# Four-layer graph network with masked attention over 32 graphs of 512 nodes

A Trainium2 kernel in Tile, and a series of changes to it. Each change is traced through the code, then its result is given.

The kernel handles graphs in 16 pairs, with `NT` = 4 node blocks, `D` = 64, `H` = 8 heads and `HID` = 128. The generator `front` runs the message-passing layers and `ln_relu` for pair `p + 1`, one segment per `next`, while the loop over `k` feeds the attention units of pairs `p` and `p - 1` to `tick`. Each unit passes through `operands`, `scores` and `weighted` in three successive ticks, and `weighted` ends in `finish`. The Tensor engine does matmuls and transposes into eight one-bank PSUM slots, the Vector, Scalar and GpSimd engines do the rest, and semaphores derived from each tile's reads and writes order the engines against each other. A tile's slot goes to a later tile of the same tag only after all accesses to the earlier one.

## The inputs

The reference program's inputs, by name, type and shape:

~~~text
x: float32 [32, 512, 64]
adj: float32 [512, 512]
L0_gnn_intervention_value: float32 [1, 64]
L0_gnn_W1: float32 [64, 128]
L0_gnn_b1: float32 [64]
L0_gnn_W2: float32 [64, 64]
L0_gnn_b2: float32 [64]
L1_gnn_net_params: float32 [8192]
L2_gnn_Wh: float32 [8, 64, 128]
L2_gnn_bh: float32 [8, 128]
L2_gnn_W_out: float32 [1024, 64]
L2_gnn_b_out: float32 [64]
L3_gnn_weight: float32 [64, 64]
L3_gnn_a: float32 [128, 1]
L3_gnn_bias: float32 [64]
~~~

## The kernel

This version passes the check below.

~~~python
from contextlib import ExitStack
import concourse.bass as bass
import concourse.tile as tile
from concourse import mybir
from concourse.masks import make_identity
from concourse._compat import with_exitstack
F32 = mybir.dt.float32
AF = mybir.ActivationFunctionType
ALU = mybir.AluOpType
AX = mybir.AxisListType
P = 128
NEG_INF = -1e16
LN_EPS = 1e-5
FMAX = 3.4028234663852886e38
@with_exitstack
def gnn_stack_kernel(
    ctx: ExitStack,
    tc: tile.TileContext,
    x: bass.AP,
    adj: bass.AP,
    iv: bass.AP,
    W1: bass.AP,
    b1: bass.AP,
    W2: bass.AP,
    b2: bass.AP,
    net_params: bass.AP,
    Wh: bass.AP,
    bh: bass.AP,
    W_out: bass.AP,
    b_out: bass.AP,
    w3: bass.AP,
    a3: bass.AP,
    bias3: bass.AP,
    out: bass.AP,
):
    nc = tc.nc
    B, N, D = x.shape
    NT = N // P
    NPAIR = B // 2
    H, _, HID = Wh.shape
    STEPS = 3
    LAYERS = 2
    R = tuple(slice(j * D, (j + 1) * D) for j in range(2))
    def blk(t):
        return slice(t * P, (t + 1) * P)
    const = ctx.enter_context(tc.tile_pool(name="const", bufs=1))
    xp = ctx.enter_context(tc.tile_pool(name="xp", bufs=3))
    lp = ctx.enter_context(tc.tile_pool(name="lp", bufs=2))
    hp = ctx.enter_context(tc.tile_pool(name="hp", bufs=4))
    ap_ = ctx.enter_context(tc.tile_pool(name="ap", bufs=3))
    up = ctx.enter_context(tc.tile_pool(name="up", bufs=2))
    cp = ctx.enter_context(tc.tile_pool(name="cp", bufs=2))
    st = ctx.enter_context(tc.tile_pool(name="st", bufs=6))
    ps_s = ctx.enter_context(tc.tile_pool(name="ps_s", bufs=3, space=bass.MemoryType.PSUM))
    ps_t = ctx.enter_context(tc.tile_pool(name="ps_t", bufs=2, space=bass.MemoryType.PSUM))
    ps_o = ctx.enter_context(tc.tile_pool(name="ps_o", bufs=1, space=bass.MemoryType.PSUM))
    ps_m = ctx.enter_context(tc.tile_pool(name="ps_m", bufs=2, space=bass.MemoryType.PSUM))
    def mm_ps():
        return ps_m.tile([P, N], F32, tag="mm", name="mm")
    def load_x(p):
        xt = xp.tile([P, NT, 2, D], F32, tag="x0", name="xt")
        for j in range(2):
            nc.sync.dma_start(
                out=xt[:, :, j, :], in_=x[2 * p + j].rearrange("(t q) d -> q t d", q=P)
            )
        return xt
    A = const.tile([P, NT, N], F32, name="A")
    nc.sync.dma_start(out=A, in_=adj.rearrange("(t q) m -> q t m", q=P))
    xts = {0: load_x(0), 1: load_x(1)}
    ident = const.tile([P, P], F32, name="ident")
    make_identity(nc, ident)
    mhalf = const.tile([P, NT * 2], F32, name="mhalf")
    nc.gpsimd.memset(mhalf, -0.5)
    ones = const.tile([P, P], F32, name="ones")
    nc.gpsimd.memset(ones, 1.0)
    ivt = const.tile([1, 2, D], F32, name="ivt")
    W1n = const.tile([P, 2, P], F32, name="W1n")
    W2n = const.tile([P, P], F32, name="W2n")
    NP = const.tile([P, LAYERS, P], F32, name="NP")
    nc.gpsimd.memset(W1n, 0.0)
    nc.gpsimd.memset(W2n, 0.0)
    nc.gpsimd.memset(NP, 0.0)
    Wh_sb = const.tile([P, H, HID], F32, name="Wh_sb")
    Wo_sb = const.tile([P, H, D], F32, name="Wo_sb")
    w3_sb = const.tile([P, D], F32, name="w3_sb")
    a1_sb = const.tile([D, 1], F32, name="a1_sb")
    a2_sb = const.tile([D, 1], F32, name="a2_sb")
    NB = H + 4
    rows = const.tile([NB, P], F32, name="rows")
    b2bc = const.tile([P, 1, 2, D], F32, name="b2bc")
    for j in range(2):
        r = R[j]
        nc.scalar.dma_start(out=ivt[:, j, :], in_=iv)
        for k in range(2):
            nc.scalar.dma_start(out=W1n[r, k, r], in_=W1[:, k * D : (k + 1) * D])
        nc.scalar.dma_start(out=W2n[r, r], in_=W2)
        nc.scalar.dma_start(out=b2bc[:, 0, j, :], in_=b2.partition_broadcast(P))
        for k, b in enumerate((b1, b2, b_out, bias3)):
            nc.scalar.dma_start(out=rows[H + k : H + k + 1, r], in_=b.rearrange("(o d) -> o d", o=1))
        nc.sync.dma_start(
            out=NP[r, :, r], in_=net_params.rearrange("(l f g) -> f l g", l=LAYERS, f=D)
        )
        nc.sync.dma_start(out=Wh_sb[r], in_=Wh.rearrange("h c d -> c h d"))
        nc.scalar.dma_start(out=w3_sb[r], in_=w3)
    nc.scalar.dma_start(out=rows[0:H, :], in_=bh)
    nc.sync.dma_start(out=Wo_sb, in_=W_out.rearrange("(h d) o -> d h o", d=HID))
    nc.scalar.dma_start(out=a1_sb, in_=a3[0:D, :])
    nc.scalar.dma_start(out=a2_sb, in_=a3[D : 2 * D, :])
    AT = const.tile([P, NT, N], F32, name="AT")
    for s in range(NT):
        pt = mm_ps()
        for t in range(NT):
            nc.tensor.transpose(pt[:, blk(t)], A[:, t, blk(s)], ident)
        nc.vector.tensor_copy(AT[:, s, :], pt)
    W1T = const.tile([P, 2, P], F32, name="W1T")
    W2T = const.tile([P, P], F32, name="W2T")
    cols = const.tile([P, NB], F32, name="cols")
    pt = mm_ps()
    nc.tensor.transpose(pt[:, 0:P], W1n[:, 0, :], ident)
    nc.tensor.transpose(pt[:, P : 2 * P], W1n[:, 1, :], ident)
    nc.tensor.transpose(pt[:, 2 * P : 3 * P], W2n, ident)
    nc.tensor.transpose(pt[:, 3 * P : 3 * P + NB], rows, ident[:NB, :NB])
    nc.vector.tensor_copy(W1T.rearrange("p k d -> p (k d)"), pt[:, 0 : 2 * P])
    nc.vector.tensor_copy(W2T, pt[:, 2 * P : 3 * P])
    nc.vector.tensor_copy(cols, pt[:, 3 * P : 3 * P + NB])
    b1c, b2c, boc, b3c = (cols[:, H + k : H + k + 1] for k in range(4))
    A3 = const.tile([P, NT, N], F32, name="A3")
    nc.gpsimd.tensor_copy(A3, A)
    for t in range(NT):
        nc.gpsimd.affine_select(
            out=A3[:, t, blk(t)],
            in_=A[:, t, blk(t)],
            pattern=[[-1, P]],
            compare_op=ALU.not_equal,
            fill=1.0,
            base=0,
            channel_multiplier=1,
        )
    a2rep = const.tile([D, P], F32, name="a2rep")
    nc.vector.tensor_scalar(a2rep, ones[0:D, :], a2_sb, None, ALU.mult)
    def ln_relu(xt, tag):
        G = NT * 2
        xf = xt.rearrange("p t j d -> p (t j) d")
        mu = st.tile([P, G], F32, tag="mu", name="mu")
        nc.vector.tensor_reduce(mu, xf, AX.X, ALU.add)
        nmu = st.tile([P, G], F32, tag="nmu", name="nmu")
        nc.vector.tensor_scalar(nmu, mu, -1.0 / D, None, ALU.mult)
        xc = lp.tile([P, G, D], F32, tag="xc", bufs=1, name="xc")
        nc.vector.tensor_tensor(xc, xf, nmu.unsqueeze(2).to_broadcast([P, G, D]), ALU.add)
        sq = lp.tile([P, G, D], F32, tag="sq", bufs=1, name="sq")
        nc.gpsimd.tensor_tensor(sq, xc, xc, ALU.mult)
        v = st.tile([P, G], F32, tag="v", name="v")
        nc.vector.tensor_reduce(v, sq, AX.X, ALU.add)
        ve = st.tile([P, G], F32, tag="ve", name="ve")
        nc.vector.tensor_scalar(ve, v, 1.0 / D, LN_EPS, ALU.mult, ALU.add)
        r = st.tile([P, G], F32, tag="r", name="r")
        nc.gpsimd.tensor_tensor(r, ve, mhalf, ALU.pow)
        z = lp.tile([P, NT, 2, D], F32, tag=tag, name="z")
        nc.vector.scalar_tensor_tensor(
            z.rearrange("p t j d -> p (t j) d"),
            xc,
            0.0,
            r.unsqueeze(2).to_broadcast([P, G, D]),
            ALU.max,
            ALU.mult,
        )
        return z
    def leaky(o, y, slope):
        nc.vector.scalar_tensor_tensor(o, y, slope, y, ALU.mult, ALU.max)
    def transposed(z, tag):
        pt = mm_ps()
        for t in range(NT):
            nc.tensor.transpose(pt[:, blk(t)], z[:, t].rearrange("p j d -> p (j d)"), ident)
        zT = lp.tile([P, N], F32, tag=tag, name="zT")
        nc.scalar.copy(zT, pt)
        return zT
    def aggregated(v, tag):
        pe = mm_ps()
        for m in range(NT):
            nc.tensor.matmul(
                pe,
                lhsT=v[:, m].rearrange("p j d -> p (j d)"),
                rhs=AT[:, m, :],
                start=(m == 0),
                stop=(m == NT - 1),
            )
        e = lp.tile([P, N], F32, tag=tag, bufs=1, name="e")
        nc.scalar.copy(e, pe)
        return e
    def by_nodes(hT, w):
        pv = mm_ps()
        for t in range(NT):
            nc.tensor.matmul(pv[:, blk(t)], lhsT=hT[:, blk(t)], rhs=w, start=True, stop=True)
        return pv.rearrange("p (t j d) -> p t j d", t=NT, j=2)
    b2all = b2bc.to_broadcast([P, NT, 2, D])
    def front(p, state):
        xt = xts.pop(p)
        if p + 2 < NPAIR:
            xts[p + 2] = load_x(p + 2)
        v = ln_relu(xt, "z")
        nc.vector.tensor_copy(v[0:1, 0], ivt)
        yield
        vT = transposed(v, "vT")
        for step in range(STEPS):
            eT = aggregated(v, "eT")
            yield
            ph = mm_ps()
            nc.tensor.matmul(ph, lhsT=W1T[:, 0, :], rhs=vT, start=True, stop=False)
            nc.tensor.matmul(ph, lhsT=W1T[:, 1, :], rhs=eT, start=False, stop=True)
            hT = lp.tile([P, N], F32, tag="hT0", bufs=1, name="hT0")
            nc.scalar.activation(hT, ph, AF.Relu, bias=b1c)
            yield
            pv = by_nodes(hT, W2T)
            v = lp.tile([P, NT, 2, D], F32, tag="v", name="v")
            for j in range(2):
                nc.vector.tensor_tensor(v[:, :, j], pv[:, :, j], b2all[:, :, j], ALU.add)
            if step < STEPS - 1:
                pT = mm_ps()
                nc.tensor.matmul(pT, lhsT=W2T, rhs=hT, start=True, stop=True)
                vT = lp.tile([P, N], F32, tag="vT", name="vT")
                nc.scalar.activation(vT, pT, AF.Identity, bias=b2c)
            yield
        x1 = xp.tile([P, NT, 2, D], F32, tag="x1", bufs=1, name="x1")
        nc.vector.tensor_tensor(x1, xt, v, ALU.add)
        z = ln_relu(x1, "z")
        yield
        for i in range(LAYERS):
            eT = aggregated(z, "eT")
            yield
            pv = by_nodes(eT, NP[:, i, :])
            if i < LAYERS - 1:
                z = lp.tile([P, NT, 2, D], F32, tag="z", name="z")
                nc.vector.tensor_scalar(z, pv, 0.0, None, ALU.max)
            else:
                x2 = xp.tile([P, NT, 2, D], F32, tag="x2", bufs=2, name="x2")
                nc.vector.scalar_tensor_tensor(x2, pv, 0.0, x1, ALU.max, ALU.add)
            yield
        z = ln_relu(x2, "z")
        yield
        state[p] = {"x2": x2, "zT": transposed(z, "zT2"), "cat": {}}
    class Unit:
        def operands(self):
            raise NotImplementedError
        def scores(self):
            hT = self.hT
            sm = ap_.tile([P, NT, N], F32, tag="sm", name="sm")
            for t in range(NT):
                ps = ps_s.tile([P, N], F32, tag="s", name="s")
                nc.tensor.matmul(ps, lhsT=hT[:, blk(t)], rhs=hT, start=True, stop=True)
                nc.vector.tensor_tensor(sm[:, t, :], ps, A[:, t, :], ALU.mult)
            u = up.tile([P, NT, N], F32, tag="u", name="u")
            nc.vector.tensor_scalar(u, sm, 0.0, NEG_INF, ALU.is_equal, ALU.mult)
            nmx = st.tile([P, NT], F32, tag="nmx", name="nmx")
            for t in range(NT):
                nc.vector.tensor_tensor_reduce(
                    sm[:, t, :], sm[:, t, :], u[:, t, :], -1.0, FMAX, ALU.add, ALU.min, nmx[:, t : t + 1]
                )
            self.softmax(sm, nmx, -1.0)
        def softmax(self, sm, nmx, sign):
            ssum = st.tile([P, NT], F32, tag="ssum", name="ssum")
            for t in range(NT):
                nc.scalar.activation(
                    sm[:, t, :],
                    sm[:, t, :],
                    AF.Exp,
                    bias=nmx[:, t : t + 1],
                    scale=sign,
                    accum_out=ssum[:, t : t + 1],
                )
            rs = st.tile([P, NT], F32, tag="rs", name="rs")
            nc.vector.reciprocal(rs, ssum)
            for t in range(NT):
                nc.gpsimd.tensor_scalar(
                    sm[:, t, :], sm[:, t, :], rs[:, t : t + 1], 1.0, ALU.mult, ALU.mult
                )
            self.prob = sm
        def weighted(self):
            width = self.hn.shape[-1]
            po = ps_o.tile([P, N], F32, tag="o", name="o")
            pts = []
            for m in range(NT):
                pt = ps_t.tile([P, N], F32, tag="pt", name="pt")
                for t in range(NT):
                    nc.tensor.transpose(pt[:, blk(t)], self.prob[:, t, blk(m)], ident)
                pT = hp.tile([P, N], F32, tag="pT", name="pT")
                nc.scalar.copy(pT, pt)
                pts.append(pT)
                if m > 0:
                    self._av(po, width, m - 1, pts[m - 1])
            self._av(po, width, NT - 1, pts[-1])
            self.finish(po[:width, :])
        def _av(self, po, width, m, pT):
            nc.tensor.matmul(
                po[:width, :], lhsT=self.hn[:, m, :], rhs=pT, start=(m == 0), stop=(m == NT - 1)
            )
    class Head(Unit):
        def __init__(self, p, j, h):
            self.p, self.j, self.h = p, j, h
        def operands(self):
            s, r = state[self.p], R[self.j]
            ph = mm_ps()
            nc.tensor.matmul(ph, lhsT=Wh_sb[r, self.h, :], rhs=s["zT"][r, :], start=True, stop=True)
            self.hT = hp.tile([HID, N], F32, tag="hT", bufs=3, name="hT")
            nc.scalar.copy(self.hT, ph)
            pn = mm_ps()
            for t in range(NT):
                nc.tensor.matmul(
                    pn[:, blk(t)], lhsT=s["zT"][r, blk(t)], rhs=Wh_sb[r, self.h, :], start=True, stop=True
                )
            self.hn = hp.tile([P, NT, HID], F32, tag="hn", name="hn")
            nc.vector.tensor_copy(self.hn.rearrange("p t d -> p (t d)"), pn)
        def finish(self, po):
            cat = state[self.p]["cat"]
            if self.h == 0:
                cat[self.j] = cp.tile([P, H, N], F32, tag="cat", name="cat")
            y = hp.tile([HID, N], F32, tag="y", name="y", bufs=2)
            nc.scalar.activation(y, po, AF.Identity, bias=cols[:, self.h : self.h + 1])
            leaky(cat[self.j][:, self.h, :], y, 0.01)
    class Narrow(Unit):
        def nodes(self):
            pn = mm_ps()
            for t in range(NT):
                nc.tensor.transpose(pn[:, t * D : (t + 1) * D], self.hT[:, blk(t)], ident[:D, :D])
            self.hn = hp.tile([P, NT, D], F32, tag="hn2", name="hn2", bufs=3)
            nc.vector.tensor_copy(self.hn.rearrange("p t d -> p (t d)"), pn[:, : NT * D])
        def residual(self, po, bias, xin, xout, slope=None):
            yT = hp.tile([D, N], F32, tag="yT", name="yT", bufs=2)
            nc.scalar.activation(yT, po, AF.Identity, bias=bias[:D])
            if slope is not None:
                leaky(yT, yT, slope)
            pn = mm_ps()
            for t in range(NT):
                nc.tensor.transpose(pn[:, t * D : (t + 1) * D], yT[:, blk(t)], ident[:D, :D])
            nc.vector.tensor_tensor(
                xout, pn[:, : NT * D].rearrange("p (t d) -> p t d", t=NT), xin, ALU.add
            )
    class Out(Narrow):
        def __init__(self, p, j):
            self.p, self.j = p, j
        def operands(self):
            cat = state[self.p]["cat"].pop(self.j)
            ph = mm_ps()
            for h in range(H):
                nc.tensor.matmul(
                    ph[:D, :], lhsT=Wo_sb[:, h, :], rhs=cat[:, h, :], start=(h == 0), stop=(h == H - 1)
                )
            self.hT = hp.tile([D, N], F32, tag="hT2", name="hT2", bufs=3)
            nc.scalar.copy(self.hT, ph[:D, :])
            self.nodes()
        def finish(self, po):
            s = state[self.p]
            if self.j == 0:
                s["x3"] = xp.tile([P, NT, 2, D], F32, tag="x3", bufs=2, name="x3")
            self.residual(po, boc, s["x2"][:, :, self.j, :], s["x3"][:, :, self.j, :], 0.01)
            if self.j == 1:
                s["zT"] = transposed(ln_relu(s["x3"], "z"), "zT3")
    class Last(Narrow):
        def __init__(self, p, j):
            self.p, self.j = p, j
        def operands(self):
            s, r = state[self.p], R[self.j]
            ph = mm_ps()
            nc.tensor.matmul(ph[:D, :], lhsT=w3_sb[r, :], rhs=s["zT"][r, :], start=True, stop=True)
            self.hT = hp.tile([D, N], F32, tag="hT2", name="hT2", bufs=3)
            nc.scalar.copy(self.hT, ph[:D, :])
            self.nodes()
            pe = mm_ps()
            for t in range(NT):
                nc.tensor.matmul(pe[:, t : t + 1], lhsT=self.hT[:, blk(t)], rhs=a1_sb, start=True, stop=True)
            self.src = st.tile([P, NT], F32, tag="src", name="src")
            nc.vector.tensor_copy(self.src, pe[:, :NT])
        def scores(self):
            pd = ps_s.tile([P, N], F32, tag="s", name="pd")
            nc.tensor.matmul(pd, lhsT=a2rep, rhs=self.hT, start=True, stop=True)
            sm = ap_.tile([P, NT, N], F32, tag="sm", name="sm")
            mx = st.tile([P, NT], F32, tag="mx", name="mx")
            for t in range(NT):
                nc.scalar.activation(sm[:, t, :], pd, AF.Identity, bias=self.src[:, t : t + 1])
                leaky(sm[:, t, :], sm[:, t, :], 0.2)
                nc.vector.tensor_tensor_reduce(
                    sm[:, t, :], sm[:, t, :], A3[:, t, :], 1.0, -FMAX, ALU.mult, ALU.max, mx[:, t : t + 1]
                )
            nmx = st.tile([P, NT], F32, tag="nmx", name="nmx")
            nc.vector.tensor_scalar(nmx, mx, -1.0, None, ALU.mult)
            self.softmax(sm, nmx, 1.0)
        def finish(self, po):
            s, b = state[self.p], 2 * self.p + self.j
            xo = xp.tile([P, NT, D], F32, tag="xo", name="xo")
            self.residual(po, b3c, s["x3"][:, :, self.j, :], xo)
            nc.sync.dma_start(out=out[b].rearrange("(t q) d -> q t d", q=P), in_=xo)
            if self.j == 1:
                del state[self.p]
    state = {}
    for _ in front(0, state):
        pass
    pending = [None, None]
    def tick(unit):
        if unit is not None:
            unit.operands()
        if pending[1] is not None:
            pending[1].scores()
        if pending[0] is not None:
            pending[0].weighted()
        pending[:] = [pending[1], unit]
    for p in range(NPAIR + 1):
        steps = front(p + 1, state) if p + 1 < NPAIR else iter(())
        for k in range(2 * H):
            if p < NPAIR:
                tick(Head(p, k // H, k % H))
                for _ in range(1 + k % 2):
                    next(steps, None)
            elif k in (0, 6, 13):
                tick(None)
                tick(None)
            if p < NPAIR and k == 12:
                tick(Out(p, 0))
            if p > 0 and k == 4:
                tick(Out(p - 1, 1))
            if p > 0 and k in (11, 12):
                tick(Last(p - 1, k - 11))
        for _ in steps:
            pass
_INS = [
    "x",
    "adj",
    "L0_gnn_intervention_value",
    "L0_gnn_W1",
    "L0_gnn_b1",
    "L0_gnn_W2",
    "L0_gnn_b2",
    "L1_gnn_net_params",
    "L2_gnn_Wh",
    "L2_gnn_bh",
    "L2_gnn_W_out",
    "L2_gnn_b_out",
    "L3_gnn_weight",
    "L3_gnn_a",
    "L3_gnn_bias",
]
_OUTS = [((32, 512, 64), "float32")]
def kernel(**inputs):
    import numpy as _np
    import concourse.bacc as _bacc
    import concourse.tile as _tile
    from concourse import mybir as _mybir
    from concourse.bass_utils import run_bass_kernel_spmd as _run
    nc = _bacc.Bacc("TRN2", target_bir_lowering=False, num_devices=1)
    arrays, args = {}, []
    for name in _INS:
        a = _np.ascontiguousarray(inputs[name])
        arrays[f"in_{name}_dram"] = a
        args.append(nc.dram_tensor(f"in_{name}_dram", a.shape, _mybir.dt.from_np(a.dtype), kind="ExternalInput").ap())
    for i, (shape, dtype) in enumerate(_OUTS):
        dt = _mybir.dt.from_np(_np.dtype(dtype))
        args.append(nc.dram_tensor(f"out_{i}_dram", shape, dt, kind="ExternalOutput").ap())
    with _tile.TileContext(nc) as tc:
        gnn_stack_kernel(tc, *args)
    r = _run(nc, [arrays], core_ids=[0])
    got = tuple(r.results[0][f"out_{i}_dram"] for i in range(len(_OUTS)))
    return got[0]
~~~

## The check

Each version is built for the chip and then run in the instruction-level simulator with its race detector on. The run must end, and the outputs must be finite and agree with the reference within bounds. A version can fail by a data race (a PSUM bank conflict among them), a semaphore race, a deadlock, NaN or inf, wrong values, a read of memory that it has not written, or a refusal by the build. The simulator fills memory that was never written with NaN and refuses most reads of bytes that still belong to an earlier tile. Tile gives a tile its slot at its first write; tiles of one tag take their slots in the order in which the code first writes them, while other ready work may be reordered; a deadlock over slots is found when the kernel is built.

## Change 1, to the kernel above

~~~diff
--- before.py
+++ after.py
@@ -49,7 +49,7 @@
     hp = ctx.enter_context(tc.tile_pool(name="hp", bufs=4))
     ap_ = ctx.enter_context(tc.tile_pool(name="ap", bufs=3))
     up = ctx.enter_context(tc.tile_pool(name="up", bufs=2))
-    cp = ctx.enter_context(tc.tile_pool(name="cp", bufs=2))
+    cp = ctx.enter_context(tc.tile_pool(name="cp", bufs=3))
     st = ctx.enter_context(tc.tile_pool(name="st", bufs=6))
     ps_s = ctx.enter_context(tc.tile_pool(name="ps_s", bufs=3, space=bass.MemoryType.PSUM))
     ps_t = ctx.enter_context(tc.tile_pool(name="ps_t", bufs=2, space=bass.MemoryType.PSUM))
~~~

The change raises the `cp` pool from two slots to three, so that three `cat` tiles of shape `[P, H, N]` can hold slots at once. Two things are to be checked: whether all the SBUF pools together fit in one partition with three slots for `cat`, and whether each `cat` slot is written again only after `Out.operands` has read its earlier tile.

The six pools declared above `cp` are placed before it. The Trainium skill's page on SBUF leaves about 208 KiB usable per partition. `const` takes 24 KiB for `A`, `AT` and `A3` plus 13.4 KiB for the rest. `xp` takes 6 + 2 + 4 + 4 + 3 = 19 KiB. `lp` takes 28 KiB, and `hp` takes 8 + 6 + 8 + 4 + 3 + 4 + 6 = 39 KiB. Three `sm` tiles make `ap` 24 KiB, and two `u` tiles make `up` 16 KiB. The sum is 163.4 KiB, so less than 45 KiB is free.

A `cat` tile `[P, H, N]` needs 8 * 512 * 4 bytes, or 16 KiB. Three slots need 48 KiB, so `cp` does not fit, and `st` is not yet counted.

`cat` tiles are first written at `k` = 2 and `k` = 10 of a round. `Out.operands` reads the first at `k == 12` and the second at `k == 4` of the next round. Every tile is read before the third tile after it is written, so reuse is in order. The build stops at `cp` for lack of space.

Verdict: the build refuses it.

Result: the version was refused by the build.

~~~text
ValueError: Not enough space for pool "cp" with 48 kb per partition, max_allocated=0 in MemoryType.SB. There was 44.4375 kb per partition left
  Pool allocated at kernel.py:52
  line 457, in kernel: gnn_stack_kernel(tc, *args)
~~~

## Change 2, to the kernel above

~~~diff
--- before.py
+++ after.py
@@ -153,8 +153,16 @@
         nc.vector.tensor_reduce(v, sq, AX.X, ALU.add)
         ve = st.tile([P, G], F32, tag="ve", name="ve")
         nc.vector.tensor_scalar(ve, v, 1.0 / D, LN_EPS, ALU.mult, ALU.add)
+        r0 = st.tile([P, G], F32, tag="r0", name="r0")
+        nc.gpsimd.tensor_tensor(r0, ve, mhalf, ALU.pow)
+        q = st.tile([P, G], F32, tag="q", name="q")
+        nc.vector.tensor_tensor(q, r0, ve, ALU.mult)
+        q2 = st.tile([P, G], F32, tag="q2", name="q2")
+        nc.vector.tensor_tensor(q2, q, r0, ALU.mult)
+        q3 = st.tile([P, G], F32, tag="q3", name="q3")
+        nc.vector.tensor_scalar(q3, q2, -0.5, 1.5, ALU.mult, ALU.add)
         r = st.tile([P, G], F32, tag="r", name="r")
-        nc.gpsimd.tensor_tensor(r, ve, mhalf, ALU.pow)
+        nc.vector.tensor_tensor(r, r0, q3, ALU.mult)
         z = lp.tile([P, NT, 2, D], F32, tag=tag, name="z")
         nc.vector.scalar_tensor_tensor(
             z.rearrange("p t j d -> p (t j) d"),
@@ -207,7 +215,7 @@
             ph = mm_ps()
             nc.tensor.matmul(ph, lhsT=W1T[:, 0, :], rhs=vT, start=True, stop=False)
             nc.tensor.matmul(ph, lhsT=W1T[:, 1, :], rhs=eT, start=False, stop=True)
-            hT = lp.tile([P, N], F32, tag="hT0", bufs=1, name="hT0")
+            hT = lp.tile([P, N], F32, tag="hT0", name="hT0")
             nc.scalar.activation(hT, ph, AF.Relu, bias=b1c)
             yield
             pv = by_nodes(hT, W2T)
@@ -220,7 +228,7 @@
                 vT = lp.tile([P, N], F32, tag="vT", name="vT")
                 nc.scalar.activation(vT, pT, AF.Identity, bias=b2c)
             yield
-        x1 = xp.tile([P, NT, 2, D], F32, tag="x1", bufs=1, name="x1")
+        x1 = xp.tile([P, NT, 2, D], F32, tag="x1", name="x1")
         nc.vector.tensor_tensor(x1, xt, v, ALU.add)
         z = ln_relu(x1, "z")
         yield
@@ -232,7 +240,7 @@
                 z = lp.tile([P, NT, 2, D], F32, tag="z", name="z")
                 nc.vector.tensor_scalar(z, pv, 0.0, None, ALU.max)
             else:
-                x2 = xp.tile([P, NT, 2, D], F32, tag="x2", bufs=2, name="x2")
+                x2 = xp.tile([P, NT, 2, D], F32, tag="x2", name="x2")
                 nc.vector.scalar_tensor_tensor(x2, pv, 0.0, x1, ALU.max, ALU.add)
             yield
         z = ln_relu(x2, "z")
~~~

The change refines the reciprocal square root in `ln_relu` through `r0`, `q`, `q2` and `q3`, and gives `hT0`, `x1` and `x2` their pools' default slot counts. Two things are to be checked: whether `r` equals `r0 * (1.5 - 0.5 * ve * r0 * r0)` with every operand written before it is read, and whether the pools with these slot counts fit in an SBUF partition.

`r0` is `ve` raised to `mhalf`, which is filled with -0.5, on GpSimd. On the Vector engine `q` is `r0 * ve`, `q2` is `q * r0`, `q3` is `q2 * -0.5 + 1.5` and `r` is `r0 * q3`. Expanded, `r` is `r0 * (1.5 - 0.5 * ve * r0 * r0)`, a Newton step on the inverse root. The Trainium skill's page on VectorE says the pipeline flush does not make a same-engine read-after-write safe. Each value here is a separate tile whose write is tracked, so each read waits for it by semaphore. All readers stand in the same call, and each tag has six slots, so no wait points forward.

`x0`, `x1` and `x2` have three 2 KiB slots, `x3` two, and `xo` three of 1 KiB, so `xp` is 25 KiB. `lp` is three single tiles, 6 KiB, plus six double ones, 24 KiB. With `const` 37.4, `hp` 39, `ap` 24, `up` 16 and `cp` 32, the sum is 203.4 KiB. `st` has fourteen tags of six 32-byte slots, 2.6 KiB. The total of 206.0 KiB is within 208 KiB.

Verdict: it passes the check.

Result: the version passed the check.

## Change 3, on top of change 2

~~~diff
--- before.py
+++ after.py
@@ -145,9 +145,9 @@
         nc.vector.tensor_reduce(mu, xf, AX.X, ALU.add)
         nmu = st.tile([P, G], F32, tag="nmu", name="nmu")
         nc.vector.tensor_scalar(nmu, mu, -1.0 / D, None, ALU.mult)
-        xc = lp.tile([P, G, D], F32, tag="xc", bufs=1, name="xc")
+        xc = lp.tile([P, G, D], F32, tag="xc", name="xc")
         nc.vector.tensor_tensor(xc, xf, nmu.unsqueeze(2).to_broadcast([P, G, D]), ALU.add)
-        sq = lp.tile([P, G, D], F32, tag="sq", bufs=1, name="sq")
+        sq = lp.tile([P, G, D], F32, tag="sq", name="sq")
         nc.gpsimd.tensor_tensor(sq, xc, xc, ALU.mult)
         v = st.tile([P, G], F32, tag="v", name="v")
         nc.vector.tensor_reduce(v, sq, AX.X, ALU.add)
@@ -215,7 +215,7 @@
             ph = mm_ps()
             nc.tensor.matmul(ph, lhsT=W1T[:, 0, :], rhs=vT, start=True, stop=False)
             nc.tensor.matmul(ph, lhsT=W1T[:, 1, :], rhs=eT, start=False, stop=True)
-            hT = lp.tile([P, N], F32, tag="hT0", name="hT0")
+            hT = lp.tile([P, N], F32, tag="hT0", bufs=1, name="hT0")
             nc.scalar.activation(hT, ph, AF.Relu, bias=b1c)
             yield
             pv = by_nodes(hT, W2T)
@@ -228,7 +228,7 @@
                 vT = lp.tile([P, N], F32, tag="vT", name="vT")
                 nc.scalar.activation(vT, pT, AF.Identity, bias=b2c)
             yield
-        x1 = xp.tile([P, NT, 2, D], F32, tag="x1", name="x1")
+        x1 = xp.tile([P, NT, 2, D], F32, tag="x1", bufs=1, name="x1")
         nc.vector.tensor_tensor(x1, xt, v, ALU.add)
         z = ln_relu(x1, "z")
         yield
@@ -240,7 +240,7 @@
                 z = lp.tile([P, NT, 2, D], F32, tag="z", name="z")
                 nc.vector.tensor_scalar(z, pv, 0.0, None, ALU.max)
             else:
-                x2 = xp.tile([P, NT, 2, D], F32, tag="x2", name="x2")
+                x2 = xp.tile([P, NT, 2, D], F32, tag="x2", bufs=2, name="x2")
                 nc.vector.scalar_tensor_tensor(x2, pv, 0.0, x1, ALU.max, ALU.add)
             yield
         z = ln_relu(x2, "z")
~~~

The change gives `xc` and `sq` two slots each and sets `hT0` and `x1` to one slot and `x2` to two. Two things are to be checked: whether the last read of an `x2` tile, in `Out.finish`, can complete without waiting on the `x2` write two pairs later, and whether the pools with two slots for `xc` and `sq` fit in an SBUF partition.

`x2` is written in the 15th segment of `front`. The loop `for _ in range(1 + k % 2)` makes its 15th call at `k` = 9, so the tile of pair `p + 2` is first written at `k` = 9 of round `p + 1`. `Out(p, 1)` enters at `k == 4` of that round, has its `scores` in the tick at `k` = 5 and its `finish` at `k` = 6. Its `tensor_tensor` is the last read of pair `p`'s `x2`, and it writes an `x3` that got its slot in the `j == 0` finish. The read therefore depends only on earlier code, and the two slots never have to hold a third tile. `hT0` is read one segment after its write, and `x1` is last read by the `x2` write, both before the next tile of the tag.

`lp` now has seven double tags at 4 KiB and two single ones, `eT` and `hT0`, at 2 KiB, which is 32 KiB. `xp` is 6 + 2 + 4 + 4 + 3 = 19 KiB. With `const` 37.4, `hp` 39, `ap` 24, `up` 16, `cp` 32 and `st` 2.6, the total is 202.0 KiB, within the 208 KiB usable.

Verdict: it passes the check.

Result: the version passed the check.

## Change 4, on top of change 3

~~~diff
--- before.py
+++ after.py
@@ -145,9 +145,9 @@
         nc.vector.tensor_reduce(mu, xf, AX.X, ALU.add)
         nmu = st.tile([P, G], F32, tag="nmu", name="nmu")
         nc.vector.tensor_scalar(nmu, mu, -1.0 / D, None, ALU.mult)
-        xc = lp.tile([P, G, D], F32, tag="xc", name="xc")
+        xc = lp.tile([P, G, D], F32, tag="xc", bufs=1, name="xc")
         nc.vector.tensor_tensor(xc, xf, nmu.unsqueeze(2).to_broadcast([P, G, D]), ALU.add)
-        sq = lp.tile([P, G, D], F32, tag="sq", name="sq")
+        sq = lp.tile([P, G, D], F32, tag="sq", bufs=1, name="sq")
         nc.gpsimd.tensor_tensor(sq, xc, xc, ALU.mult)
         v = st.tile([P, G], F32, tag="v", name="v")
         nc.vector.tensor_reduce(v, sq, AX.X, ALU.add)
~~~

The change returns the `xc` and `sq` tiles of `ln_relu` from two slots each to one. Two things are to be checked: whether the `z` write that last reads `xc` can obtain its slot without waiting on work behind a later `xc` write, and whether `tensor_reduce` into `v` has finished reading `sq` before the next `ln_relu` call overwrites it.

Within a round, tag `z` is written by `ln_relu(xt, "z")` at `k` = 0, by `Out.finish` at `k` = 6, by `ln_relu(x1, "z")` at `k` = 7, by the `tensor_scalar` on `pv` at `k` = 8 and by `ln_relu(x2, "z")` at `k` = 10. The last reads, in `aggregated` or `transposed`, come at `k` = 1, 6, 7, 9 and 11. Every tile is read out before the next one of the tag is written, and there are two slots. A `z` write thus waits only on earlier code, reads `xc`, and frees its single slot for the next call. `ln_relu` holds no `yield`, so two calls never interleave in the code.

`sq` has one slot, and its only reader is `tensor_reduce` into `v`. The next `sq` write waits for that read to release the slot. The data chain agrees: the next `sq` needs the next `xc`, which needs the earlier `z` write, which needs `r`, and `r` comes from `v` through `ve` and `r0`. No wait points forward, and `lp` shrinks by 4 KiB, so space is no obstacle.

Verdict: it passes the check.

Result: the version passed the check.

## Change 5, on top of change 2

~~~diff
--- before.py
+++ after.py
@@ -49,7 +49,7 @@
     hp = ctx.enter_context(tc.tile_pool(name="hp", bufs=4))
     ap_ = ctx.enter_context(tc.tile_pool(name="ap", bufs=3))
     up = ctx.enter_context(tc.tile_pool(name="up", bufs=2))
-    cp = ctx.enter_context(tc.tile_pool(name="cp", bufs=2))
+    cp = ctx.enter_context(tc.tile_pool(name="cp", bufs=3))
     st = ctx.enter_context(tc.tile_pool(name="st", bufs=6))
     ps_s = ctx.enter_context(tc.tile_pool(name="ps_s", bufs=3, space=bass.MemoryType.PSUM))
     ps_t = ctx.enter_context(tc.tile_pool(name="ps_t", bufs=2, space=bass.MemoryType.PSUM))
@@ -145,9 +145,9 @@
         nc.vector.tensor_reduce(mu, xf, AX.X, ALU.add)
         nmu = st.tile([P, G], F32, tag="nmu", name="nmu")
         nc.vector.tensor_scalar(nmu, mu, -1.0 / D, None, ALU.mult)
-        xc = lp.tile([P, G, D], F32, tag="xc", bufs=1, name="xc")
+        xc = lp.tile([P, G, D], F32, tag="xc", name="xc")
         nc.vector.tensor_tensor(xc, xf, nmu.unsqueeze(2).to_broadcast([P, G, D]), ALU.add)
-        sq = lp.tile([P, G, D], F32, tag="sq", bufs=1, name="sq")
+        sq = lp.tile([P, G, D], F32, tag="sq", name="sq")
         nc.gpsimd.tensor_tensor(sq, xc, xc, ALU.mult)
         v = st.tile([P, G], F32, tag="v", name="v")
         nc.vector.tensor_reduce(v, sq, AX.X, ALU.add)
@@ -308,7 +308,7 @@
             s, r = state[self.p], R[self.j]
             ph = mm_ps()
             nc.tensor.matmul(ph, lhsT=Wh_sb[r, self.h, :], rhs=s["zT"][r, :], start=True, stop=True)
-            self.hT = hp.tile([HID, N], F32, tag="hT", bufs=3, name="hT")
+            self.hT = hp.tile([HID, N], F32, tag="hT", name="hT")
             nc.scalar.copy(self.hT, ph)
             pn = mm_ps()
             for t in range(NT):
@@ -321,9 +321,9 @@
             cat = state[self.p]["cat"]
             if self.h == 0:
                 cat[self.j] = cp.tile([P, H, N], F32, tag="cat", name="cat")
-            y = hp.tile([HID, N], F32, tag="y", name="y", bufs=2)
-            nc.scalar.activation(y, po, AF.Identity, bias=cols[:, self.h : self.h + 1])
-            leaky(cat[self.j][:, self.h, :], y, 0.01)
+            nc.scalar.activation(
+                cat[self.j][:, self.h, :], po, AF.Prelu, bias=cols[:, self.h : self.h + 1], alpha=0.01
+            )
     class Narrow(Unit):
         def nodes(self):
             pn = mm_ps()
@@ -331,11 +331,9 @@
                 nc.tensor.transpose(pn[:, t * D : (t + 1) * D], self.hT[:, blk(t)], ident[:D, :D])
             self.hn = hp.tile([P, NT, D], F32, tag="hn2", name="hn2", bufs=3)
             nc.vector.tensor_copy(self.hn.rearrange("p t d -> p (t d)"), pn[:, : NT * D])
-        def residual(self, po, bias, xin, xout, slope=None):
+        def residual(self, po, bias, xin, xout, **act):
             yT = hp.tile([D, N], F32, tag="yT", name="yT", bufs=2)
-            nc.scalar.activation(yT, po, AF.Identity, bias=bias[:D])
-            if slope is not None:
-                leaky(yT, yT, slope)
+            nc.scalar.activation(yT, po, bias=bias[:D], **act)
             pn = mm_ps()
             for t in range(NT):
                 nc.tensor.transpose(pn[:, t * D : (t + 1) * D], yT[:, blk(t)], ident[:D, :D])
@@ -358,10 +356,12 @@
         def finish(self, po):
             s = state[self.p]
             if self.j == 0:
-                s["x3"] = xp.tile([P, NT, 2, D], F32, tag="x3", bufs=2, name="x3")
-            self.residual(po, boc, s["x2"][:, :, self.j, :], s["x3"][:, :, self.j, :], 0.01)
+                s["x3"] = xp.tile([P, NT, 2, D], F32, tag="x3", name="x3")
+            self.residual(
+                po, boc, s["x2"][:, :, self.j, :], s["x3"][:, :, self.j, :], func=AF.Prelu, alpha=0.01
+            )
             if self.j == 1:
-                s["zT"] = transposed(ln_relu(s["x3"], "z"), "zT3")
+                s["zT"] = transposed(ln_relu(s["x3"], "z3"), "zT3")
     class Last(Narrow):
         def __init__(self, p, j):
             self.p, self.j = p, j
@@ -383,8 +383,7 @@
             sm = ap_.tile([P, NT, N], F32, tag="sm", name="sm")
             mx = st.tile([P, NT], F32, tag="mx", name="mx")
             for t in range(NT):
-                nc.scalar.activation(sm[:, t, :], pd, AF.Identity, bias=self.src[:, t : t + 1])
-                leaky(sm[:, t, :], sm[:, t, :], 0.2)
+                nc.scalar.activation(sm[:, t, :], pd, AF.Prelu, bias=self.src[:, t : t + 1], alpha=0.2)
                 nc.vector.tensor_tensor_reduce(
                     sm[:, t, :], sm[:, t, :], A3[:, t, :], 1.0, -FMAX, ALU.mult, ALU.max, mx[:, t : t + 1]
                 )
@@ -394,7 +393,7 @@
         def finish(self, po):
             s, b = state[self.p], 2 * self.p + self.j
             xo = xp.tile([P, NT, D], F32, tag="xo", name="xo")
-            self.residual(po, b3c, s["x3"][:, :, self.j, :], xo)
+            self.residual(po, b3c, s["x3"][:, :, self.j, :], xo, func=AF.Identity)
             nc.sync.dma_start(out=out[b].rearrange("(t q) d -> q t d", q=P), in_=xo)
             if self.j == 1:
                 del state[self.p]
@@ -420,10 +419,8 @@
             elif k in (0, 6, 13):
                 tick(None)
                 tick(None)
-            if p < NPAIR and k == 12:
-                tick(Out(p, 0))
-            if p > 0 and k == 4:
-                tick(Out(p - 1, 1))
+            if p > 0 and k in (4, 5):
+                tick(Out(p - 1, k - 4))
             if p > 0 and k in (11, 12):
                 tick(Last(p - 1, k - 11))
         for _ in steps:
~~~

The change fuses bias and leaky slope into `AF.Prelu` activations, runs both `Out` units in the following round, adds tag `z3`, and alters several slot counts, including three for `cat`. Two things are to be checked: whether both `Out` units release their `cat` tiles before `Head.finish` needs a fourth slot, and whether all pools with the new counts fit in an SBUF partition.

The first `cat` tile of pair `p` is first written at `k` = 2 of round `p`, the second at `k` = 10. `Out(p, 0)` now reads at `k` = 4 of round `p + 1`, and `Out(p, 1)` at `k` = 5. At `k` = 2 of round `p + 1` the next pair's first tile takes the third slot. The fourth tile is first written at `k` = 10, after both reads, so three slots are enough and no wait closes a circle.

`xp` has four tags of three 2 KiB slots and 3 KiB for `xo`, which is 27 KiB. `lp` has nine double tags, with `xc`, `sq`, `hT0` and the new `z3` among them, plus one `eT` slot, which is 38 KiB. `hp` loses `y` and gains one `hT` slot: 8 + 8 + 8 + 3 + 4 + 6 = 37 KiB. With `const` 37.4, `ap` 24 and `up` 16, the pools above `cp` take 179.4 KiB. Under 29 KiB of the usable 208 KiB remains. Three 16 KiB `cat` slots need 48 KiB, so the build stops at `cp`.

Verdict: the build refuses it.

Result: the version was refused by the build.

~~~text
ValueError: Not enough space for pool "cp" with 48 kb per partition, max_allocated=0 in MemoryType.SB. There was 28.4375 kb per partition left
  Pool allocated at kernel.py:52
  line 462, in kernel: gnn_stack_kernel(tc, *args)
~~~
